# A change to a kernel

A Trainium2 kernel in raw Bass. Each change is traced through the code before it is run; then its result is given, and at the end why.

## The inputs

From the reference program:

~~~python
kernel_name = 'mk_decoder_preln_d1_seqx_r8_791d06'
~~~

The reference program's inputs, by name, type and shape:

~~~text
x: float32 [64, 128, 128]
ctx_1024: float32 [64, 77, 128]
L0_attn_Wq: float32 [128, 1024]
L0_attn_Wk: float32 [128, 1024]
L0_attn_Wv: float32 [128, 1024]
L0_attn_Wo: float32 [1024, 128]
L0_attn_proj: float32 [64, 64]
L0_xattn_ln_l_w: float32 [128]
L0_xattn_ln_l_b: float32 [128]
L0_xattn_ln_c_w: float32 [128]
L0_xattn_ln_c_b: float32 [128]
L0_xattn_Wq: float32 [128, 1024]
L0_xattn_Wkv: float32 [128, 2048]
L0_xattn_Wo: float32 [1024, 128]
L0_xattn_bo: float32 [128]
L0_ffn_weight: float32 [128, 128]
~~~

## The kernel

This version passes the check below. Parts that the changes do not touch are left out, as marked.

~~~python
import concourse.bass as bass
from concourse import mybir
from contextlib import ExitStack
def decoder_layer(nc, x, ctx_in, wq1, wk1, wv1, wo1, proj, lnl_w, lnl_b, lnc_w, lnc_b,
                  wq2, wkv2, wo2, bo2, w_ffn, out):
    F32 = mybir.dt.float32
    F32R = mybir.dt.float32r
    ALU = mybir.AluOpType
    ACT = mybir.ActivationFunctionType
    AX = mybir.AxisListType
    NB, S, D = x.shape
    C = ctx_in.shape[1]
    HD = proj.shape[0]
    NH = wq1.shape[1] // HD
    NP = NH // 2
    GB = 4
    NG = NB // GB
    W = GB * S
    GC = GB * C
    INNER = NH * HD
    HALF = INNER // 2
    QH = 4
    NQ = NH // QH
    QC = QH * C
# ... lines 25 to 30 left out
    with stack:
# ... lines 32 to 70 left out
        PS = stack.enter_context(nc.psum_tensor("PS", [128, 8, 512], F32))
# ... lines 72 to 81 left out
        with prep_stack:
# ... lines 83 to 92 left out
            with nc.Block() as block:
# ... lines 94 to 183 left out
                def _(dve):
# ... lines 185 to 188 left out
                    for i, (hi, lo) in enumerate(((wv1_hi, wv1_lo), (wv2_hi, wv2_lo))):
                        dve.wait_ge(wv_hi_done, i + 1)
                        dve.tensor_tensor(lo[:], rawv[i][:], hi[:].bitcast(F32), ALU.subtract).then_inc(wv_done, 1)
# ... lines 192 to 198 left out
        with ExitStack() as pa:
# ... lines 200 to 216 left out
            B_QK, B_MISC, B_A, B_O, B_OT, B_ACC = 0, 1, 2, 4, 6, 7
            q_proj, k_proj = asem("q_proj"), asem("k_proj")
            nq_done, nk_done = asem("nq_done"), asem("nk_done")
            eq_done, ek_done = asem("eq_done"), asem("ek_done")
            fq_done, fk_done = asem("fq_done"), asem("fk_done")
            a_done, mask_done = asem("a_done"), asem("mask_done")
            av_done, norm_done = asem("av_done"), asem("norm_done")
            den_done, rden_done = asem("den_done"), asem("rden_done")
            ot_done, ote_done, wo_done = asem("ot_done"), asem("ote_done"), asem("wo_done")
# ... lines 226 to 233 left out
            def use(g, first, p, kind):
                i = p + (1 if p > 3 else 0)
                if kind == "xt":
                    i = 4
# ... lines 238 to 249 stand in the diff
                                          ALU.subtract, ALU.mult)
                i.then_inc(xn_ready, 1)
            def split3(pe, dst, w_hi, w_lo, x_hi, x_lo):
# ... lines 253 to 255 left out
            def v_args(b, half, hi, lo):
                s, c = slice(b * S, (b + 1) * S), slice(half * HALF, (half + 1) * HALF)
                return hi[:, s], lo[:, s], wv1_hi[:, c], wv1_lo[:, c]
            with nc.Block() as block:
# ... lines 260 to 263 left out
                def _(pe):
                    def xt_transposes(g, i):
# ... lines 266 to 268 left out
                        for b in range(GB):
                            mm = pe.transpose(PS[:, B_MISC, b * S:(b + 1) * S], xn[:, b, :], ident[:])
                        mm.then_inc(xt_done, 1)
                    def v_half(b, half, hi, lo, i):
                        pe.wait_ge(misc_free, i)
                        split3(pe, PS[:, B_MISC, :], *v_args(b, half, hi, lo)).then_inc(v_mm, 1)
                    def proj_step(p, w_hi, w_lo, hi, lo, done):
                        c = slice(p * 128, (p + 1) * 128)
                        split3(pe, PS[:, B_QK, :], w_hi[:, c], w_lo[:, c], hi[:], lo[:]).then_inc(done, 1)
# ... lines 278 to 282 left out
                    def wo_step(p):
                        mm = pe.matmul(PS[:, B_ACC, :], wo1_sb[:, p, :], ot[:, p % 2, :],
                                       start=(p == 0), stop=(p == NP - 1))
                        mm.then_inc(wo_done, 1)
                    def fin_transposes(i, n):
                        pe.wait_ge(acc_evac, n)
                        pe.wait_ge(misc_free, i)
                        for b in range(GB):
                            mm = pe.transpose(PS[:, B_MISC, b * S:(b + 1) * S], acc_sb[:, b * S:(b + 1) * S], ident[:])
                        mm.then_inc(fin_done, 1)
                    def ot_transposes(p):
                        for b in range(GB):
                            mm = pe.transpose(PS[:, B_OT, b * S:(b + 1) * S],
                                              on[:, p % 2, b, :, :].rearrange("s h d -> s (h d)"), ident[:])
                        mm.then_inc(ot_done, 1)
                    def group(g, first, last):
                        for p in range(NP):
                            u = NP * g + p
                            begin = first and p == 0
                            more = not (last and p == NP - 1)
                            nxt = (p + 1) % NP
                            hi, lo = (xtn_hi, xtn_lo) if p == NP - 1 else (xt_hi, xt_lo)
                            if more:
                                if p == 0:
                                    pe.wait_ge(cur_ready, g + 1)
                                if p == NP - 1:
                                    pe.wait_ge(misc_free, use(g, first, 3, "xt") + 1)
                                pe.wait_ge(fk_done, u + 1)
# ... lines 311 to 325 stand in the diff
                                    pe.wait_ge(ote_done, u - 1)
                                ot_transposes((p - 1) % NP)
# ... lines 328 to 337 stand in the diff
                                pe.wait_ge(misc_free, use(g, first, 3, "v") + 1)
                            for h in range(2):
                                pe.wait_ge(mask_done, 2 * u + 1 + h)
                                for b in range(GB):
                                    mm = pe.matmul(PS[:, B_O + h, b * (HD + 1):(b + 1) * (HD + 1)],
                                                   am[:, p % 2, h, b, :], v[:, b, 2 * p + h, :], start=True, stop=True)
                            mm.then_inc(av_done, 1)
                            if not begin:
# ... lines 346 to 348 left out
                                wo_step((p - 1) % NP)
                            if p == 1 and not first:
                                fin_transposes(use(g, first, 1, "fin"), g)
                            if p == 3 and not last:
                                xt_transposes(g + 1, use(g, first, 3, "xt"))
# ... lines 354 to 361 left out
                    U = NP * NG
                    pe.wait_ge(norm_done, U)
                    pe.wait_ge(ote_done, U - 1)
                    ot_transposes(NP - 1)
                    pe.wait_ge(ote_done, U)
# ... lines 367 to 369 left out
                def _(act):
                    def exp_step(u1, mm, e, read, negative, done):
                        act.wait_ge(mm, u1)
                        if read is not None:
                            act.wait_ge(*read)
                        act.activation(e[:], PS[:, B_QK, :], ACT.Relu, scale=-1.0).then_inc(negative, 1)
                        act.wait_ge(negative, u1)
                        act.activation(e[:], e[:], ACT.Exp, scale=-1.0).then_inc(done, 1)
                    def v_evac(b, half, n):
                        act.wait_ge(v_mm, n)
                        act.activation(v[:, b, half * NP:(half + 1) * NP, 0:HD],
                                       PS[:, B_MISC, :].rearrange("s (h d) -> s h d", d=HD),
                                       ACT.Copy).then_inc(misc_free, 1)
                    def ot_evac(p, n):
                        act.wait_ge(ot_done, n)
                        act.activation(ot[:, p % 2, :], PS[:, B_OT, :], ACT.Copy).then_inc(ote_done, 1)
                    def xt_hi_evac(n):
                        act.wait_ge(xt_done, n)
                        act.activation(xtn_hi[:], PS[:, B_MISC, :], ACT.Copy).then_inc(xthi_done, 1)
                    def copy_over():
                        act.activation(xt_hi[:], xtn_hi[:].bitcast(F32), ACT.Copy)
                        act.activation(xt_lo[:], xtn_lo[:].bitcast(F32), ACT.Copy).then_inc(cur_ready, 1)
                    def acc_to_sbuf(n):
                        act.wait_ge(wo_done, NP * n)
                        act.activation(acc_sb[:], PS[:, B_ACC, :], ACT.Copy).then_inc(acc_evac, 1)
                    def group(g, first, last):
                        for p in range(NP):
# ... lines 397 to 412 stand in the diff
                                v_evac(p, 1, u + GB + 1)
# ... lines 414 to 419 stand in the diff
                                act.wait_ge(k_proj, u + 1)
                                act.wait_ge(misc_free, use(g, first, 3, "xt") + 1)
                                copy_over()
# ... lines 423 to 427 left out
                    exp_step(1, q_proj, e_q, None, nq_done, eq_done)
                    exp_step(1, k_proj, e_k, None, nk_done, ek_done)
                    group(0, True, False)
                    with act.Fori(1, NG - 1) as g:
                        group(g, False, False)
                    group(NG - 1, False, True)
                    act.wait_ge(wo_done, NP * NG - 2)
                    ot_evac(NP - 1, NP * NG)
                    acc_to_sbuf(NG)
# ... lines 437 to 447 left out
                def _(dve):
# ... lines 449 to 452 left out
                    def mask(p, h, n):
                        dve.wait_ge(a_done, n)
                        dve.tensor_tensor(am[:, p % 2, h], PS[:, B_A + h, :].rearrange("k (b s) -> k b s", s=S),
                                          causal[:].broadcast_to([128, GB, S]), ALU.mult).then_inc(mask_done, 1)
# ... lines 457 to 467 left out
                    def xt_lo_evac(n):
                        dve.wait_ge(xthi_done, n)
                        dve.tensor_tensor(xtn_lo[:], PS[:, B_MISC, :], xtn_hi[:].bitcast(F32), ALU.subtract)\
                           .then_inc(misc_free, 1)
# ... lines 472 to 476 left out
                    def group(g, first, last):
                        for p in range(NP):
                            u = NP * g + p
                            begin = first and p == 0
# ... lines 481 to 505 stand in the diff
                    feature(1, 0, e_k, ek_done, fk, fk_done)
                    group(0, True, False)
                    dve.wait_ge(x_in[2], 16)
                    with dve.Fori(1, NG - 1) as g:
                        group(g, False, False)
                    group(NG - 1, False, True)
                    residual(NG - 1, NG)
        with ExitStack() as pb:
# ... lines 514 to 517 left out
            cn = bsb("b_cn", [C, GB, D])
            cy = bsb("b_cy", [D, GC])
            ct_hi, ct_lo = bsb("b_ct_hi", [D, GC], F32R), bsb("b_ct_lo", [D, GC], F32R)
            ctn_hi, ctn_lo = bsb("b_ctn_hi", [D, GC], F32R), bsb("b_ctn_lo", [D, GC], F32R)
            ln_x = bsb("b_ln_x", [128, GB, D])
            lat_t = bsb("b_lat_t", [D, W])
            gs = bsb("b_gs", [D, 2, GB, QC])
            e = bsb("b_e", [128, 2, GB, QC])
            sums = bsb("b_sums", [128, GB * QH])
            rsum = bsb("b_rsum", [128, GB * QH, 1])
            pt = bsb("b_pt", [C, GB, QH, S])
            v2 = bsb("b_v2", [C, GB, NH, HD])
            ot2 = bsb("b_ot2", [128, 2, W])
# ... lines 531 to 533 left out
            P_ACC, P_G, P_S, P_PT, P_MISC = 0, 1, 3, 5, 7
            g_mm, g_ev = bsem("g_mm"), bsem("g_ev")
            s_mm, s_ev = bsem("s_mm"), bsem("s_ev")
            clipped, summed, inverted, p_ready = bsem("clipped"), bsem("summed"), bsem("inverted"), bsem("p_ready")
            pt_mm, pt_ev = bsem("pt_mm"), bsem("pt_ev")
            pv_mm, ot_ev, wo_mm = bsem("pv_mm"), bsem("ot_ev"), bsem("wo_mm")
            v2_mm = bsem("v2_mm")
            misc2 = bsem("misc2")
            acc2_ev, fin2_mm = bsem("acc2_ev"), bsem("fin2_mm")
            st_done, mv_done, var_done, f_done = bsem("st_done"), bsem("mv_done"), bsem("var_done"), bsem("f_done")
            cn_ready, lnx_ready, fn_ready = bsem("cn_ready"), bsem("lnx_ready"), bsem("fn_ready")
            ct_mm, cthi_done, ctn_ready, ct_cur = bsem("ct_mm"), bsem("cthi_done"), bsem("ctn_ready"), bsem("ct_cur")
# ... lines 546 to 569 stand in the diff
                i.then_inc(st_done, 1)
                dve.wait_ge(st_done, n + 1)
                variance(dve, parts, n, a, b, mv_done, var_done)
# ... lines 573 to 578 left out
            with nc.Block() as block:
                @block.sync
                def _(sp):
                    def store(g, i):
                        sp.wait_ge(misc2, i + 1)
# ... lines 584 to 590 stand in the diff
                @block.gpsimd
                def _(pool):
                    with pool.Fori(0, 3 * NG) as n:
                        pool.wait_ge(var_done, n + 1)
                        pool.tensor_tensor(r1[:, :, 0], t1[:, :, 0], minus_half[:, 0:GB], ALU.pow).then_inc(f_done, 1)
                @block.tensor
                def _(pe):
                    def three(dst, w_hi, w_lo, x_hi, x_lo):
# ... lines 599 to 606 stand in the diff
                            three(PS[:, P_G + i % 2, 0:GC], m_hi[:, h, :], m_lo[:, h, :], hi[:], lo[:]).then_inc(g_mm, 1)
                    def v_step(b, half, hi, lo, i):
                        pe.wait_ge(misc2, i)
                        s, c = slice(b * C, (b + 1) * C), slice(half * HALF, (half + 1) * HALF)
                        three(PS[0:C, P_MISC, :], hi[:, s], lo[:, s], wv2_hi[:, c], wv2_lo[:, c]).then_inc(v2_mm, 1)
                    def four_transposes(src, done):
                        for b in range(GB):
                            mm = pe.transpose(PS[:, P_MISC, b * S:(b + 1) * S], src(b), ident[:])
                        mm.then_inc(done, 1)
                    def ct_transposes(n, i):
                        pe.wait_ge(cn_ready, n)
                        if i is not None:
                            pe.wait_ge(misc2, i)
                        for b in range(GB):
                            mm = pe.transpose(PS[:, P_MISC, b * C:(b + 1) * C], cn[:, b, :], ident[0:C, 0:C])
                        mm.then_inc(ct_mm, 1)
                    def lt_transposes(n, i):
                        pe.wait_ge(lnx_ready, n)
                        pe.wait_ge(misc2, i)
                        four_transposes(lambda b: ln_x[:, b, :], lt_mm)
                    def fin_transposes(n, i):
                        pe.wait_ge(acc2_ev, n)
                        pe.wait_ge(misc2, i)
                        four_transposes(lambda b: acc2_sb[:, b * S:(b + 1) * S], fin2_mm)
                    def ft_transposes(n, i):
                        pe.wait_ge(fn_ready, n)
                        pe.wait_ge(misc2, i)
                        four_transposes(lambda b: fn[:, b, :], ft_mm)
                    def ffn(i_ft, i):
                        pe.wait_ge(misc2, i_ft + 1)
                        pe.wait_ge(misc2, i)
                        for b in range(GB):
                            s = slice(b * S, (b + 1) * S)
                            pe.matmul(PS[:, P_MISC, s], ft_hi[:, s], sign_t[:], start=True, stop=False)
                            mm = pe.matmul(PS[:, P_MISC, s], ft_lo[:, s], sign_t[:], start=False, stop=True)
                        mm.then_inc(ff_mm, 1)
                    def wo_step(q, n):
                        pe.wait_ge(ot_ev, n)
                        for pp in range(2):
                            k = 2 * q + pp
                            mm = pe.matmul(PS[:, P_ACC, :], wo2_sb[:, k, :], ot2[:, pp, :],
                                           start=(k == 0), stop=(k == NP - 1))
                        mm.then_inc(wo_mm, 1)
                    def scores(q, u, begin):
# ... lines 651 to 679 stand in the diff
                            u = NQ * g + q
# ... lines 681 to 743 stand in the diff
                @block.scalar
                def _(act):
                    def copy(dst, src, done):
                        act.activation(dst, src, ACT.Copy).then_inc(done, 1)
                    def ct_hi_step(i):
                        act.wait_ge(misc2, i + 1)
                        copy(ctn_hi[:], cy[:], cthi_done)
                    def copy_over():
                        act.activation(ct_hi[:], ctn_hi[:].bitcast(F32), ACT.Copy)
                        copy(ct_lo[:], ctn_lo[:].bitcast(F32), ct_cur)
                    def v_ev(b, half, n):
                        act.wait_ge(v2_mm, n)
                        copy(v2[:, b, half * NP:(half + 1) * NP, :],
                             PS[0:C, P_MISC, :].rearrange("c (h d) -> c h d", d=HD), misc2)
                    def exp_step(q, u):
                        for b in range(GB):
# ... lines 760 to 773 stand in the diff
                    def ft_hi_step(n):
                        act.wait_ge(ft_mm, n)
                        copy(ft_hi[:], PS[:, P_MISC, :], fthi_done)
# ... lines 777 to 782 stand in the diff
                                act.wait_ge(pt_mm, GB * (u - 1))
# ... lines 784 to 821 stand in the diff
                @block.vector
                def _(dve):
                    A2, B2 = 1.0 + EPS_LN, EPS_OUT * EPS_LN
                    def x_of(g):
# ... lines 826 to 839 stand in the diff
                        dve.tensor_scalar(cy[:], PS[:, P_MISC, 0:GC], lnc_w_sb[:], lnc_b_sb[:], ALU.mult, ALU.add)\
                           .then_inc(misc2, 1)
                    def ct_lo_step(n):
                        dve.wait_ge(cthi_done, n)
                        dve.tensor_tensor(ctn_lo[:], cy[:], ctn_hi[:].bitcast(F32), ALU.subtract).then_inc(ctn_ready, 1)
                    def lat_step(n):
# ... lines 846 to 856 stand in the diff
                        dve.wait_ge(s_ev, GB * (u + 1))
                        dve.tensor_scalar(flat, flat, EXP_HI, EXP_LO, ALU.min, ALU.max).then_inc(clipped, 1)
                        dve.wait_ge(clipped, u + 1)
                        dve.reduce_sum(sums[:], rows, AX.X).then_inc(summed, 1)
                        dve.wait_ge(summed, u + 1)
                        dve.reciprocal(rsum[:, :, 0], sums[:]).then_inc(inverted, 1)
                        dve.wait_ge(inverted, u + 1)
                        dve.tensor_tensor(rows, rows, rsum[:].broadcast_to([128, GB * QH, C]), ALU.mult)\
                           .then_inc(p_ready, 1)
                    def residual(g, n):
                        dve.wait_ge(fin2_mm, n)
                        xs = X[:, bass.ts(g, GB), :]
                        dve.tensor_tensor(xs, PS[:, P_MISC, :].rearrange("s (b d) -> s b d", d=D), xs, ALU.add)\
                           .then_inc(misc2, 1)
                    def ft_lo_step(n):
                        dve.wait_ge(fthi_done, n)
                        dve.tensor_tensor(ft_lo[:], PS[:, P_MISC, :], ft_hi[:].bitcast(F32), ALU.subtract)\
                           .then_inc(misc2, 1)
                    def last_residual(g, n):
                        dve.wait_ge(ff_mm, n)
                        xs = X[:, bass.ts(g, GB), :]
                        dve.tensor_tensor(xs, PS[:, P_MISC, :].rearrange("s (b d) -> s b d", d=D), xs, ALU.add)\
                           .then_inc(misc2, 1)
# ... lines 880 to 924 stand in the diff
        'L0_xattn_ln_l_b', 'L0_xattn_ln_c_w', 'L0_xattn_ln_c_b', 'L0_xattn_Wq', 'L0_xattn_Wkv', 'L0_xattn_Wo',
        'L0_xattn_bo', 'L0_ffn_weight']
def kernel(**inputs):
# ... lines 928 to 933 left out
    for name in _INS:
        a = _np.ascontiguousarray(inputs[name])
        arrays[f"in_{name}"] = a
        args.append(nc.dram_tensor(f"in_{name}", a.shape, _mybir.dt.from_np(a.dtype), kind="ExternalInput").ap())
    shape = inputs['x'].shape
    args.append(nc.dram_tensor("out_x", shape, _mybir.dt.float32, kind="ExternalOutput").ap())
# ... lines 940 to 942 left out
~~~

## The check

Each version is built for the chip and then run in the instruction-level simulator with its race detector on. The run must end, and the outputs must be finite and agree with the reference within bounds. A version can fail by a data race, a semaphore race, a deadlock, NaN or inf, wrong values, a read of memory that it has not written, or a refusal by the build. The simulator fills memory that was never written with NaN and refuses most reads of bytes that still belong to an earlier tile.

## Change 1, to the kernel above

~~~diff
--- before.py
+++ after.py
@@ -238,12 +238,13 @@
                 if not first and (p > 1 or kind == "fin"):
                     i += 1
                 return (N_PRO if first else 2 * NP * 0 + 10 * g + 4) + (i if not (kind == "fin") else 2)
-            def ln_group(dve, g, n):
+            def ln_factor(dve, g, n):
                 for b in range(GB):
                     i = dve.bn_stats(st6[:, b, :], X[:, g * GB + b, :])
                 i.then_inc(ln_st, 1)
                 dve.wait_ge(ln_st, n + 1)
                 variance(dve, 128, n, 1.0, EPS_OUT, ln_mv, ln_v)
+            def ln_apply(dve, g, n):
                 dve.wait_ge(ln_r, n + 1)
                 for b in range(GB):
                     i = dve.tensor_scalar(xn[:, b, :], X[:, g * GB + b, :], mean[:, b, :], r1[:, b, :],
@@ -311,15 +312,19 @@
                                 proj_step(nxt, wq1_hi, wq1_lo, hi, lo, q_proj)
                             pe.wait_ge(fq_done, u + 1)
                             pe.wait_ge(fk_done, u + 1)
-                            for h in range(2):
-                                if not begin:
-                                    pe.wait_ge(mask_done, 2 * u - 1 + h)
-                                for b in range(GB):
+                            if not begin:
+                                pe.wait_ge(mask_done, 2 * u)
+                            for b in range(GB):
+                                for h in range(2):
                                     r = slice(h * HD, (h + 1) * HD)
                                     c = slice(b * S, (b + 1) * S)
                                     mm = pe.matmul(PS[:, B_A + h, c], fk[r, p % 2, c], fq[r, p % 2, c],
                                                    start=True, stop=True)
-                                mm.then_inc(a_done, 1)
+                            mm.then_inc(a_done, 1)
+                            if p < GB:
+                                v_half(p, 1, xt_hi, xt_lo, use(g, first, p, "v"))
+                            elif not last:
+                                v_half(p - GB, 0, xtn_hi, xtn_lo, use(g, first, p, "v"))
                             if not begin:
                                 pe.wait_ge(norm_done, u)
                                 if not (first and p == 1):
@@ -328,10 +333,6 @@
                             if more:
                                 pe.wait_ge(fq_done, u + 2)
                                 proj_step(nxt, wk1_hi, wk1_lo, hi, lo, k_proj)
-                            if p < GB:
-                                v_half(p, 1, xt_hi, xt_lo, use(g, first, p, "v"))
-                            elif not last:
-                                v_half(p - GB, 0, xtn_hi, xtn_lo, use(g, first, p, "v"))
                             if p == 0:
                                 pe.wait_ge(misc_free, use(g, first, 0, "v"))
                             if p == GB:
@@ -397,16 +398,10 @@
                             u = NP * g + p
                             begin = first and p == 0
                             more = not (last and p == NP - 1)
+                            if p == 1 and not first:
+                                acc_to_sbuf(g)
                             if more:
                                 exp_step(u + 2, q_proj, e_q, (fq_done, u + 1), nq_done, eq_done)
-                            if not begin:
-                                if not (first and p < 3):
-                                    act.wait_ge(wo_done, u - 2)
-                                ot_evac((p - 1) % NP, u)
-                            if p == 0 and not first:
-                                acc_to_sbuf(g)
-                            if more:
-                                exp_step(u + 2, k_proj, e_k, (fk_done, u + 1), nk_done, ek_done)
                             if p < GB:
                                 if not first:
                                     act.wait_ge(av_done, NP * g)
@@ -414,6 +409,12 @@
                             elif not last:
                                 act.wait_ge(av_done, u - p + NP // 2)
                                 v_evac(p - GB, 0, u + GB + 1)
+                            if not begin:
+                                if not (first and p < 3):
+                                    act.wait_ge(wo_done, u - 2)
+                                ot_evac((p - 1) % NP, u)
+                            if more:
+                                exp_step(u + 2, k_proj, e_k, (fk_done, u + 1), nk_done, ek_done)
                             if p == 3 and not last:
                                 xt_hi_evac(g + 2)
                             if p == NP - 1 and not last:
@@ -481,25 +482,26 @@
                             more = not (last and p == NP - 1)
                             if not (first and p < 2):
                                 dve.wait_ge(av_done, u - 1)
-                            mask(p, 0, 2 * u + 1)
+                            if p == 4 and not last:
+                                xt_lo_evac(g + 2)
+                            mask(p, 0, u + 1)
                             if more:
                                 feature(u + 2, (p + 1) % 2, e_q, eq_done, fq, fq_done)
-                            mask(p, 1, 2 * u + 2)
+                            mask(p, 1, u + 1)
                             if p == 0 and not last:
                                 if first:
                                     dve.wait_ge(x_in[1], 16)
-                                ln_group(dve, g + 1, g + 1)
+                                ln_factor(dve, g + 1, g + 1)
+                            if p == 1 and not last:
+                                ln_apply(dve, g + 1, g + 1)
                             if p == 2 and not first:
                                 residual(g - 1, g)
                             if more:
                                 feature(u + 2, (p + 1) % 2, e_k, ek_done, fk, fk_done)
-                            if p == 3 and not last:
-                                pass
-                            if p == 4 and not last:
-                                xt_lo_evac(g + 2)
                             normalise(p, u + 1, None if first and p < 2 else u - 1)
                     dve.wait_ge(x_in[0], 16)
-                    ln_group(dve, 0, 0)
+                    ln_factor(dve, 0, 0)
+                    ln_apply(dve, 0, 0)
                     xt_lo_evac(1)
                     dve.wait_ge(ones_set, 1)
                     feature(1, 0, e_q, eq_done, fq, fq_done)
@@ -546,24 +548,22 @@
             lt_mm = bsem("lt_mm")
             ft_mm, fthi_done, ff_mm = bsem("ft_mm"), bsem("fthi_done"), bsem("ff_mm")
             x_out = bsem("x_out")
-            M_PRO = 4
+            M_PRO = 3
             def m_use(g, first, last, q, kind, i=0):
                 order = []
                 for qq in range(NQ):
+                    if qq == 0:
+                        order.append((qq, "lt", 0))
                     if qq == 2 and not last:
                         order.append((qq, "ct", 0))
                     if qq == 3 and not first:
-                        order.append((qq, "ft", 0))
+                        order += [(qq, "ft", 0), (qq, "ff", 0)]
                     if not (last and qq == 3):
                         order += [(qq, "v", 0), (qq, "v", 1)]
                     if qq == 1 and not first:
                         order.append((qq, "fin", 0))
-                    if qq == 3 and not first:
-                        order.append((qq, "ff", 0))
-                    if qq == 3 and not last:
-                        order.append((qq, "lt", 0))
-                return (M_PRO if first else 13 * g + 1) + order.index((q, kind, i))
-            M_END = 13 * (NG - 1) + 1 + 9
+                return (M_PRO if first else 13 * g) + order.index((q, kind, i))
+            M_END = 13 * (NG - 1) + 10
             def norm_factor(dve, src, parts, n, a, b):
                 for k in range(GB):
                     i = dve.bn_stats(st6[0:parts, k, :], src(k))
@@ -584,7 +584,7 @@
                         sp.dma_start(out[bass.ts(g, GB)].rearrange("b s d -> s b d"), X[:, bass.ts(g, GB), :])\
                           .then_inc(x_out, 16)
                     with sp.Fori(0, NG - 2) as g:
-                        store(g, 13 * g + 25)
+                        store(g, 13 * g + 23)
                     store(NG - 2, M_END - 1)
                     store(NG - 1, M_END + 2)
                     sp.wait_ge(x_out, 16 * NG)
@@ -599,8 +599,8 @@
                         pe.matmul(dst, w_hi, x_hi, start=True, stop=False)
                         pe.matmul(dst, w_hi, x_lo, start=False, stop=False)
                         return pe.matmul(dst, w_lo, x_hi, start=False, stop=True)
-                    def g_step(q, hi, lo, base):
-                        for i in range(QH):
+                    def g_heads(q, heads, hi, lo, base):
+                        for i in heads:
                             h = QH * q + i
                             if not (isinstance(base, int) and base + i < 2):
                                 pe.wait_ge(g_ev, base + i - 1)
@@ -651,29 +651,29 @@
                         pe.wait_ge(g_ev, QH * (u + 1))
                         for b in range(GB):
                             if b < 2 and not begin:
-                                pe.wait_ge(ot_ev, 2 * (u - 2) + b + 1)
+                                pe.wait_ge(ot_ev, u - 1)
                             elif b >= 2 or not (isinstance(u, int) and u == 0):
                                 pe.wait_ge(s_ev, GB * u + b - 1)
                             pe.matmul(PS[:, P_S + b % 2, 0:QC], lat_t[:, b * S:(b + 1) * S], gs[:, q % 2, b, :],
                                       start=True, stop=True).then_inc(s_mm, 1)
-                    def pt_step(q, v, begin):
+                    def pt_part(q, v, bs, begin):
                         pe.wait_ge(p_ready, v + 1)
-                        for b in range(GB):
+                        for b in bs:
                             if not (begin and b < 2):
                                 pe.wait_ge(pt_ev, GB * v + b - 1)
                             for i in range(QH):
                                 mm = pe.transpose(PS[0:C, P_PT + b % 2, i * S:(i + 1) * S],
                                                   e[:, q % 2, b, i * C:(i + 1) * C], ident[:])
                             mm.then_inc(pt_mm, 1)
-                    def pv_step(q, v, exps):
-                        pe.wait_ge(s_ev, exps)
-                        pe.wait_ge(pt_ev, GB * (v + 1))
-                        for pp in range(2):
-                            for b in range(GB):
+                    def pv_part(q, v, bs):
+                        pe.wait_ge(pt_ev, GB * v + bs[-1] + 1)
+                        for b in bs:
+                            for pp in range(2):
                                 for i in range(2):
                                     mm = pe.matmul(PS[i * HD:(i + 1) * HD, P_S + pp, b * S:(b + 1) * S],
                                                    v2[:, b, QH * q + 2 * pp + i, :], pt[:, b, 2 * pp + i, :],
                                                    start=True, stop=True)
+                        if bs[-1] == GB - 1:
                             mm.then_inc(pv_mm, 1)
                     def group(g, first, last):
                         for q in range(NQ):
@@ -681,63 +681,73 @@
                             more = not (last and q == NQ - 1)
                             def at(kind, i=0):
                                 return m_use(g, first, last, q, kind, i)
+                            hi, lo = (ctn_hi, ctn_lo) if q == NQ - 1 else (ct_hi, ct_lo)
                             if more:
                                 if q == 0:
                                     pe.wait_ge(ct_cur, g + 1)
                                 if q == NQ - 1:
                                     pe.wait_ge(ctn_ready, g + 2)
-                                hi, lo = (ctn_hi, ctn_lo) if q == NQ - 1 else (ct_hi, ct_lo)
-                                g_step((q + 1) % NQ, hi, lo, QH * (u + 1))
+                                g_heads((q + 1) % NQ, (0, 1), hi, lo, QH * (u + 1))
+                            if q == 0:
+                                lt_transposes(g + 1, at("lt"))
                             if not (first and q < 2):
                                 if q == 2 and not first:
                                     pe.wait_ge(acc2_ev, g)
-                                wo_step((q - 2) % NQ, 2 * (u - 1))
+                                wo_step((q - 2) % NQ, u - 1)
+                            if more:
+                                g_heads((q + 1) % NQ, (2, 3), hi, lo, QH * (u + 1))
                             if q == 0:
-                                pe.wait_ge(misc2, 2 if first else 13 * g + 1)
+                                pe.wait_ge(misc2, at("lt") + 1)
                             scores(q, u, first and q < 2)
                             if q == 2 and not last:
                                 ct_transposes(g + 2, at("ct"))
                             if q == 3 and not first:
                                 ft_transposes(g, at("ft"))
-                            if not (first and q == 0):
-                                pt_step((q - 1) % NQ, u - 1, first and q == 1)
-                            if q == 0:
-                                v_step(2, 0, ct_hi, ct_lo, at("v", 0))
-                                v_step(3, 0, ct_hi, ct_lo, at("v", 1))
-                            elif q < 3:
-                                v_step(2 * q - 2, 1, ct_hi, ct_lo, at("v", 0))
-                                v_step(2 * q - 1, 1, ct_hi, ct_lo, at("v", 1))
-                            elif not last:
-                                v_step(0, 0, ctn_hi, ctn_lo, at("v", 0))
-                                v_step(1, 0, ctn_hi, ctn_lo, at("v", 1))
-                            if not (first and q == 0):
+                            def v_turn(i):
+                                if q == 0:
+                                    v_step(2 + i, 0, ct_hi, ct_lo, at("v", i))
+                                elif q < 3:
+                                    v_step(2 * q - 2 + i, 1, ct_hi, ct_lo, at("v", i))
+                                elif not last:
+                                    v_step(i, 0, ctn_hi, ctn_lo, at("v", i))
+                            previous = not (first and q == 0)
+                            if previous:
+                                pt_part((q - 1) % NQ, u - 1, (0, 1), first and q == 1)
+                            if q < 3:
+                                v_turn(0)
+                            if previous:
+                                pt_part((q - 1) % NQ, u - 1, (2, 3), first and q == 1)
+                            if q == 3 and not first:
+                                ffn(at("ft"), at("ff"))
+                            if previous:
                                 if q == 1:
                                     pe.wait_ge(misc2, m_use(g, first, last, 0, "v", 1) + 1)
                                 if q == 3:
                                     pe.wait_ge(misc2, m_use(g, first, last, 2, "v", 1) + 1)
-                                pv_step((q - 1) % NQ, u - 1, GB * (u + 1))
+                                pe.wait_ge(s_ev, GB * (u + 1))
+                                pv_part((q - 1) % NQ, u - 1, (0, 1))
+                            v_turn(1 if q < 3 else 0)
+                            if previous:
+                                pv_part((q - 1) % NQ, u - 1, (2, 3))
+                            if q == 3:
+                                v_turn(1)
                             if q == 1 and not first:
                                 fin_transposes(g, at("fin"))
-                            if q == 3 and not first:
-                                ffn(m_use(g, first, last, 3, "ft"), at("ff"))
-                            if q == 3 and not last:
-                                lt_transposes(g + 2, at("lt"))
                     pe.wait_ge(consts, 2)
                     ct_transposes(1, None)
-                    lt_transposes(1, 1)
                     pe.wait_ge(ctn_ready, 1)
-                    v_step(0, 0, ctn_hi, ctn_lo, 2)
-                    v_step(1, 0, ctn_hi, ctn_lo, 3)
-                    g_step(0, ctn_hi, ctn_lo, 0)
+                    v_step(0, 0, ctn_hi, ctn_lo, 1)
+                    g_heads(0, range(QH), ctn_hi, ctn_lo, 0)
+                    v_step(1, 0, ctn_hi, ctn_lo, 2)
                     group(0, True, False)
                     with pe.Fori(1, NG - 1) as g:
                         group(g, False, False)
                     group(NG - 1, False, True)
                     U = NQ * NG
-                    wo_step(NQ - 2, 2 * (U - 1))
-                    pt_step(NQ - 1, U - 1, False)
-                    pv_step(NQ - 1, U - 1, GB * U)
-                    wo_step(NQ - 1, 2 * U)
+                    wo_step(NQ - 2, U - 1)
+                    pt_part(NQ - 1, U - 1, range(GB), False)
+                    pv_part(NQ - 1, U - 1, range(GB))
+                    wo_step(NQ - 1, U)
                     fin_transposes(NG, M_END)
                     ft_transposes(NG, M_END + 1)
                     ffn(M_END + 1, M_END + 2)
@@ -760,14 +770,19 @@
                             act.wait_ge(s_mm, GB * u + b + 1)
                             act.activation(e[:, q % 2, b, :], PS[:, P_S + b % 2, 0:QC], ACT.Exp, scale=SCALE)\
                                .then_inc(s_ev, 1)
-                    def pt_ev_step(v):
-                        for b in range(GB):
+                    def g_ev_step(q, base):
+                        for i in range(QH):
+                            act.wait_ge(g_mm, base + i + 1)
+                            copy(gs[:, q % 2, :, i * C:(i + 1) * C],
+                                 PS[:, P_G + i % 2, 0:GC].rearrange("p (b c) -> p b c", c=C), g_ev)
+                    def pt_ev_part(v, bs):
+                        for b in bs:
                             act.wait_ge(pt_mm, GB * v + b + 1)
                             copy(pt[:, b], PS[0:C, P_PT + b % 2, :].rearrange("c (h s) -> c h s", s=S), pt_ev)
                     def ot_ev_step(v):
-                        for pp in range(2):
-                            act.wait_ge(pv_mm, 2 * v + pp + 1)
-                            copy(ot2[:, pp, :], PS[:, P_S + pp, :], ot_ev)
+                        act.wait_ge(pv_mm, v + 1)
+                        act.activation(ot2[:, 0, :], PS[:, P_S, :], ACT.Copy)
+                        copy(ot2[:, 1, :], PS[:, P_S + 1, :], ot_ev)
                     def acc_ev_step(n):
                         act.wait_ge(wo_mm, NQ * n)
                         act.activation(acc2_sb[:], PS[:, P_ACC, :], ACT.Identity, bias=bo_sb[:]).then_inc(acc2_ev, 1)
@@ -777,6 +792,10 @@
                     def group(g, first, last):
                         for q in range(NQ):
                             u = NQ * g + q
+                            if not (last and q == NQ - 1):
+                                if not (first and q == 0):
+                                    act.wait_ge(s_mm, GB * u)
+                                g_ev_step((q + 1) % NQ, QH * (u + 1))
                             if q == 1 and not first:
                                 acc_ev_step(g)
                             if not (first and q < 2):
@@ -784,38 +803,45 @@
                             exp_step(q, u)
                             if q == 3 and not first:
                                 ft_hi_step(g)
-                            if not (first and q == 0):
-                                pt_ev_step(u - 1)
-                            n = 2 * u + 2
-                            if q == 0:
-                                v_ev(2, 0, n + 1)
-                                v_ev(3, 0, n + 2)
-                            elif q < 3:
-                                if q == 1 and not first:
-                                    act.wait_ge(pv_mm, 2 * NQ * g)
-                                v_ev(2 * q - 2, 1, n + 1)
-                                v_ev(2 * q - 1, 1, n + 2)
-                            elif not last:
-                                act.wait_ge(pv_mm, 2 * (u - 1))
-                                v_ev(0, 0, n + 1)
-                                v_ev(1, 0, n + 2)
+                            def v_turn(i):
+                                n = 2 * u + 3 + i
+                                if q == 0:
+                                    v_ev(2 + i, 0, n)
+                                elif q < 3:
+                                    v_ev(2 * q - 2 + i, 1, n)
+                                elif not last:
+                                    v_ev(i, 0, n)
+                            if q == 1 and not first:
+                                act.wait_ge(pv_mm, NQ * g)
+                            if q == 3:
+                                act.wait_ge(pv_mm, u - 1)
+                            previous = not (first and q == 0)
+                            if previous:
+                                pt_ev_part(u - 1, (0, 1))
+                            if q < 3:
+                                v_turn(0)
+                            if previous:
+                                pt_ev_part(u - 1, (2, 3))
                             if q == 2 and not last:
                                 ct_hi_step(m_use(g, first, last, 2, "ct"))
+                            v_turn(1 if q < 3 else 0)
+                            if previous:
+                                ot_ev_step(u - 1)
                             if q == 3 and not last:
+                                v_turn(1)
                                 act.wait_ge(ctn_ready, g + 2)
                                 copy_over()
-                            if not (first and q == 0):
-                                ot_ev_step(u - 1)
                     ct_hi_step(0)
                     act.wait_ge(ctn_ready, 1)
                     copy_over()
                     v_ev(0, 0, 1)
+                    g_ev_step(0, 0)
                     v_ev(1, 0, 2)
                     group(0, True, False)
                     with act.Fori(1, NG - 1) as g:
                         group(g, False, False)
                     group(NG - 1, False, True)
-                    pt_ev_step(NQ * NG - 1)
+                    pt_ev_part(NQ * NG - 1, range(GB))
                     ot_ev_step(NQ * NG - 1)
                     acc_ev_step(NG)
                     ft_hi_step(NG)
@@ -826,14 +852,17 @@
                         return lambda k: X[:, g * GB + k, :]
                     def c_of(g):
                         return lambda k: CX[:, g * GB + k, :]
-                    def norm_ctx(g, n):
+                    def factor_ctx(g, n):
                         norm_factor(dve, c_of(g), C, n, 1.0, EPS_LN)
+                    def apply_ctx(g, n):
                         norm_apply(dve, c_of(g), cn, C, n, cn_ready)
-                    def norm_lat(g, n):
+                    def factor_lat(g, n):
                         norm_factor(dve, x_of(g), 128, n, A2, B2)
+                    def apply_lat(g, n):
                         norm_apply(dve, x_of(g), ln_x, 128, n, lnx_ready)
-                    def norm_ffn(g, n):
+                    def factor_ffn(g, n):
                         norm_factor(dve, x_of(g), 128, n, 1.0, EPS_OUT)
+                    def apply_ffn(g, n):
                         norm_apply(dve, x_of(g), fn, 128, n, fn_ready)
                     def cy_step(n):
                         dve.wait_ge(ct_mm, n)
@@ -846,11 +875,6 @@
                         dve.wait_ge(lt_mm, n)
                         dve.tensor_scalar(lat_t[:], PS[:, P_MISC, :], lnl_w_sb[:], lnl_b_sb[:], ALU.mult, ALU.add)\
                            .then_inc(misc2, 1)
-                    def g_ev_step(q, base):
-                        for i in range(QH):
-                            dve.wait_ge(g_mm, base + i + 1)
-                            dve.tensor_copy(gs[:, q % 2, :, i * C:(i + 1) * C],
-                                            PS[:, P_G + i % 2, 0:GC].rearrange("p (b c) -> p b c", c=C)).then_inc(g_ev, 1)
                     def softmax(q, u):
                         flat = e[:, q % 2].rearrange("s b c -> s (b c)")
                         rows = flat.rearrange("s (r c) -> s r c", c=C)
@@ -880,45 +904,46 @@
                     def group(g, first, last):
                         for q in range(NQ):
                             u = NQ * g + q
-                            if not (last and q == NQ - 1):
-                                if not (first and q == 0):
-                                    dve.wait_ge(s_mm, GB * u)
-                                g_ev_step((q + 1) % NQ, QH * (u + 1))
+                            n = 2 if first else 3 * g + 1
+                            if q == 0:
+                                lat_step(g + 1)
+                                if not last:
+                                    factor_ctx(g + 1, n)
+                            if q == 1 and not last:
+                                apply_ctx(g + 1, n)
+                                factor_lat(g + 1, n + 1)
                             if q == 2 and not first:
                                 residual(g - 1, g)
                             if q == 2 and not last:
-                                cy_step(g + 2)
+                                apply_lat(g + 1, n + 1)
                             if q == 2 and not first:
                                 dve.wait_ge(misc2, m_use(g, first, last, 1, "fin") + 1)
+                                dve.memset(rsum[:, 0, :], 0.0)
+                                factor_ffn(g - 1, n if last else n + 2)
+                            if q == 2 and not last:
+                                cy_step(g + 2)
+                            if q == 3 and not first:
+                                apply_ffn(g - 1, n if last else n + 2)
+                                ft_lo_step(g)
+                                last_residual(g - 1, g)
                             softmax(q, u)
-                            if q == 0 and not last:
-                                norm_ctx(g + 1, 2 if first else 3 * g + 1)
-                            if q == 1 and not last:
-                                norm_lat(g + 1, 3 if first else 3 * g + 2)
                             if q == 2 and not last:
                                 ct_lo_step(g + 2)
-                            if q == 2 and not first:
-                                norm_ffn(g - 1, 3 * g + 1 if last else 3 * g + 3)
-                            if q == 3 and not first:
-                                ft_lo_step(g)
-                            if q == 3 and not first:
-                                last_residual(g - 1, g)
-                            if q == 3 and not last:
-                                lat_step(g + 2)
                     dve.wait_ge(ctx_loaded, 16)
-                    norm_ctx(0, 0)
-                    norm_lat(0, 1)
+                    factor_ctx(0, 0)
+                    apply_ctx(0, 0)
+                    factor_lat(0, 1)
                     cy_step(1)
+                    apply_lat(0, 1)
                     ct_lo_step(1)
-                    lat_step(1)
-                    g_ev_step(0, 0)
                     group(0, True, False)
                     with dve.Fori(1, NG - 1) as g:
                         group(g, False, False)
                     group(NG - 1, False, True)
                     residual(NG - 1, NG)
                     dve.wait_ge(misc2, M_END + 1)
-                    norm_ffn(NG - 1, 3 * NG - 1)
+                    factor_ffn(NG - 1, 3 * NG - 1)
+                    apply_ffn(NG - 1, 3 * NG - 1)
                     ft_lo_step(NG)
                     last_residual(NG - 1, NG)
 _INS = ['x', 'ctx_1024', 'L0_attn_Wq', 'L0_attn_Wk', 'L0_attn_Wv', 'L0_attn_Wo', 'L0_attn_proj', 'L0_xattn_ln_l_w',
~~~

### Trace

1. Hunks in order.
 - `ln_group` splits into `ln_factor`/`ln_apply`.
 - PE phase A: one `a_done` per step (banks 2, 3), loops swapped, `v_half` (bank 1) moved up.
 - ACT phase A: `acc_to_sbuf` to p=1, `v_evac` before `ot_evac`.
 - DVE phase A: masks wait `u + 1`, `xt_lo_evac` first at p=4.
 - Phase B: `M_PRO`, `m_use`, `M_END` and store indices renumbered for `misc2`.
 - PE phase B: `g_heads`, `pt_part`, `pv_part`, `v_turn`, `lt` moved to q=0, `ot_ev` halved.
 - ACT phase B: takes over `g_ev_step`, splits `pt_ev`, one `ot_ev` and one `pv_mm` per step.
 - DVE phase B: factor/apply split, new `dve.memset(rsum[:, 0, :], 0.0)`, `lat_step(g + 1)` at q=0.

2. Does the single `a_done` release a mask early? `mm.then_inc(a_done, 1)` sits on the last of eight matmuls; the Trainium skill's TensorE page says matmuls start and end in program order, so count u+1 covers both banks. Both masks wait u+1. The next scores wait `mask_done, 2 * u`: step u-1 gives counts 2u-1 and 2u. Alternating h uses two row tiles, but banks 2 and 3 differ. That closes reuse.

3. Does moving `v_half` ahead of `ot_transposes` tangle PE and ACT? At p=2 in a middle group PE does scores, then waits for the residual to free bank 1. DVE reaches `residual` after mask 0, `feature` on e_q and mask 1; these need the scores and ACT's q exp, both earlier. ACT then runs `v_evac`, `ot_evac`, k exp; PE runs v, ot, k projection. The orders agree, with no cycle. At p=4 DVE opens with `xt_lo_evac`, needing ACT's p=3 `xt_hi_evac` and PE's p=3 transposes, both behind p=3 masks only.

4. `acc_to_sbuf(g)` at p=1 waits `wo_done, NP * g`. That last `wo_step` is PE's at p=0, needing `ot_evac` from ACT's p=0. No circle. The wait guarding bank 7 before p=1's `wo_step` would be in lines 346-348, left out; `fin_transposes` itself waits `acc_evac, n`.

5. Is xn overwritten too soon by `ln_apply` at p=1? Its reader is the previous group's p=3 transpose; DVE passed `xthi_done` at p=4 after it. The factors are applied before another `ln_factor`. Closed.

6. `misc2` by hand. Prologue: ct, v, v = 3 = `M_PRO`. First group: lt, v, v, v, v, ct, v, v, v, v = 10, reaching 13. Middle group: lt 0, v 1-2, v 3-4, fin 5, ct 6, v 7-8, ft 9, ff 10, v 11-12, giving 13 and base 13g. Last: lt 0, v 1-4, fin 5, v 6-7, ft 8, ff 9 = 10, so `M_END` is 13(NG-1)+10. PE's issue order matches, including q=3, where `ffn` precedes both v turns. Store g waits for ff in group g+1: 13(g+1)+10 = 13g+23, as written; the last two are `M_END - 1` and `M_END + 2`. Each use waits for the preceding increment, so no wait can be met by a different one.

7. v counts: prologue 1, 2; u=0 gives `n = 2 * u + 3 + i` = 3, 4; u=3 gives 9, 10; u=4 gives 11, 12. PE issues two per step in this order. For v2 overwrites, q=1 waits `pv_mm, NQ * g` (v=4g-1 finished) and q=3 waits u-1 = 4g+2 (v=4g+1 finished). Half 1 and half 0 respectively are then free. New values reach PE through the `misc2` waits at q=1 and q=3.

8. Banks 3 and 4 alternate between scores and pv. At u=2, scores wait `ot_ev, u - 1` = 1, the evacuation of v=0. pv for v=u-1 starts only after `s_ev, GB * (u + 1)`. `ot_ev` rises on the second of two ACT copies, and ACT is strict FIFO by the TensorE page, so the first copy is ahead of it. ot2 reuse: `pv_mm` for v follows `wo_step` for v-1 on PE. The tail lacks an explicit `s_ev` wait, but `p_ready` U follows DVE's wait on all those exps.

9. Is `pt_part`/`pv_part` able to hang around `v_turn`? At q=2 PE does pt(0,1), v0, pt(2,3), pv(0,1), v1, pv(2,3); ACT does pt_ev(0,1), v0, pt_ev(2,3), `ct_hi_step`, v1, ot_ev. v0 needs ct evacuated: DVE's `cy_step` precedes `softmax`, itself waiting only for the transposes. At q=3 `ffn` waits for `ft_lo_step`, which needs `ft_hi_step`, ahead of pt_ev on ACT. Softmax then follows without PE needing it this step.

10. `g_ev_step` on ACT: base=4(u+1). PE's head i waits `base + i - 1`, the bank two heads back. ACT's `s_mm, GB * u` frees slot (q+1)%2 of gs, read by scores u-1. PE's heads 2, 3 sit behind lt and `wo_step`, whose waits ACT satisfied in the previous step. In the prologue PE does v, g, v and ACT evacuates v, g, v. ScalarE may read PSUM and write SBUF.

11. Normalisation state is shared, so a factor before an earlier apply would corrupt it. The order is ctx factor q=0, ctx apply then lat factor q=1, lat apply then ffn factor q=2, ffn apply q=3. Numbers: prologue 0, 1; first group 2, 3; g=1: 4, 5, 6; last 3NG-2; tail 3NG-1: 3NG in all, matching Pool's loop. ln_x from group g is transposed at g+1, q=0, with `lnx_ready` g+2 on both sides. lat_t is rewritten after `lt_mm`, behind earlier scores on PE.

12. Does the `memset` destroy a live reciprocal? Its last reader is the q=1 softmax multiply, before `residual` on DVE; the preceding wait on fin's `misc2` is met only by that residual. DVE is strict FIFO, so the multiply has finished. At q=2 `softmax` rewrites all of rsum by `reciprocal` behind `clipped` and `summed` waits, and the multiply waits `inverted`. The column of zeros is never read. A [128, 1] fp32 SBUF memset is legal.

13. Weighing: no fault found on the printed lines. The riskiest new access is pv into banks 3 and 4 with v turns between its halves; it is closed by `pe.wait_ge(s_ev, GB * (u + 1))` and `pe.wait_ge(ot_ev, u - 1)`. The remaining doubt is in unprinted waits such as those at 346-348. The forecast is a pass.

Verdict before the run: it passes the check (chance of passing: 88 in 100).

### Result

The version passed the check.

## Why change 1 passed

A near version deadlocked:

~~~text
DeadlockException: Deadlock detected!
simulate(): machine quiescent with 17 timeline(s) still parked — deadlock:
  Core 0: ACT waits for PE, PE waits for ACT.
  The program has branches, so an instruction said to be still to come may never run.
  Core 0: ACT is stuck at I-1477 (Activation, kernel.py:381): v_mm (Sem134) is 8 and must be >= 9. PE I-466 (Matmult, kernel.py:256) would add 1,
~~~

From that version to this one:

~~~diff
--- before.py
+++ after.py
@@ -483,4 +483,6 @@
                             if not (first and p < 2):
                                 dve.wait_ge(av_done, u - 1)
+                            if p == 4 and not last:
+                                xt_lo_evac(g + 2)
                             mask(p, 0, u + 1)
                             if more:
@@ -497,6 +499,4 @@
                             if more:
                                 feature(u + 2, (p + 1) % 2, e_k, ek_done, fk, fk_done)
-                            if p == 4 and not last:
-                                xt_lo_evac(g + 2)
                             normalise(p, u + 1, None if first and p < 2 else u - 1)
                     dve.wait_ge(x_in[0], 16)
@@ -563,6 +563,6 @@
                     if qq == 1 and not first:
                         order.append((qq, "fin", 0))
-                return (M_PRO if first else 13 * g + 1) + order.index((q, kind, i))
-            M_END = 13 * (NG - 1) + 1 + 11
+                return (M_PRO if first else 13 * g) + order.index((q, kind, i))
+            M_END = 13 * (NG - 1) + 10
             def norm_factor(dve, src, parts, n, a, b):
                 for k in range(GB):
@@ -585,5 +585,5 @@
                           .then_inc(x_out, 16)
                     with sp.Fori(0, NG - 2) as g:
-                        store(g, 13 * g + 24)
+                        store(g, 13 * g + 23)
                     store(NG - 2, M_END - 1)
                     store(NG - 1, M_END + 2)
~~~

The order most easily broken is at p=4 in the first kernel phase. There PE's `v_half(p - GB, 0, xtn_hi, xtn_lo, ...)` now comes before the k projection, and ACT's `v_evac(p - GB, 0, u + GB + 1)` before the k exp. That `v_half` starts with `pe.wait_ge(misc_free, i)`, and the count it needs includes the increment of `xt_lo_evac`.

In this version DVE runs `xt_lo_evac(g + 2)` at p=4 before the masks and features. It needs only `xthi_done`, which ACT raised at p=3.

The near version had the same call after `feature(u + 2, (p + 1) % 2, e_k, ek_done, fk, fk_done)`. That feature needs ACT's k exp, which sits behind `v_evac`; `v_evac` needs `v_half`, and `v_half` needs `xt_lo_evac`. The circle closes.

The message fits: at g=0, p=4, u=4, `u + GB + 1` is 9, and `v_mm` stands at 8. It names only ACT and PE; DVE's place in the circle comes from the code. "PE waits for ACT" is likely `misc_free`, which both ACT and DVE raise.

The rule comes from the code: an increment that a wait needs must not sit behind an instruction that needs that wait's result.

On a chip. No chip run of this version is shown, and a pass in the simulator leaves that open.

The trace in hindsight. Step 3 decided it: it placed `xt_lo_evac` at the opening of p=4 and found no circle. One phrase there is false: "both behind p=3 masks only". Before the p=3 transposes PE also passes `pe.wait_ge(norm_done, u)` and `pe.wait_ge(fq_done, u + 2)`. DVE meets both by the end of its p=3 step, so the order stands. The step did not say what a later place for the call would do.

Step 10 has a loose phrase too: "whose waits ACT satisfied in the previous step". `lt_transposes` also waits `lnx_ready`, which DVE's `apply_lat` raises in the prologue or at q=2 of the group before. That comes earlier still, so the order stands.

Recounted and right: the 10, 13 and 10 uses of `misc2`, `13 * g + 23`, the v counts, and the 3NG normalisations.

Step 4 left the bank 7 guard to left-out lines; the result settles that doubt for the simulator only.

To carry over. When a PE step and its ACT evacuation are moved ahead of a projection and its exp, check that the DVE increment freeing their PSUM bank does not sit behind a DVE wait on that exp.
